# Late weight loads and zero-row writes moved from the Activation queue to the SP queue in parts between phase A steps; a one-column Exp added at the end of each phase A step on ScalarE

A Trainium2 kernel in raw Bass, reviewed for correctness before it was run.

## The reference

~~~python
import numpy as np
import jax
import jax.numpy as jnp
def _softmax(x, axis=-1):
    return jax.nn.softmax(x, axis=axis)
def _gelu(x):
    return jax.nn.gelu(x, approximate=True)
def _silu(x):
    return jax.nn.silu(x)
def _sigmoid(x):
    return jax.nn.sigmoid(x)
def _layernorm(x, axis=-1, eps=1e-05):
    m = jnp.mean(x, axis=axis, keepdims=True)
    v = jnp.var(x, axis=axis, keepdims=True)
    return (x - m) / jnp.sqrt(v + eps)
def _scatter_add(tgt, idx, src, axis=0):
    return tgt.at[idx].add(src)
def _segment_sum(src, seg, n):
    return jax.ops.segment_sum(src, seg, n)
kernel_name = 'mk_sandwich_d1_jaxref_r8_8942dd'
def setup_inputs(seed: int=0):
    np.random.seed(seed)
    _w = jnp.asarray
    def _L0_attn_setup():
        import jax, jax.numpy as jnp
        import numpy as np
        import math
        HIDDEN = 128
        HEADS = 16
        HEAD_DIM = HIDDEN // HEADS
        NUM_FEATURES = 64
        B, N = (4, 512)
        def _feature_map(x, rf):
            proj = jnp.einsum('bhnd,fd->bhnf', x, rf) / jnp.sqrt(jnp.float32(NUM_FEATURES))
            norm = jnp.linalg.norm(x, axis=-1, keepdims=True)
            return jnp.exp(proj - norm)
        key = jax.random.key(seed)
        ks = jax.random.split(key, 5)
        x = jax.random.normal(ks[0], (B, N, HIDDEN), dtype=jnp.float32)
        w_qkv = jax.random.normal(ks[1], (3 * HIDDEN, HIDDEN), dtype=jnp.float32) / math.sqrt(HIDDEN)
        w_out = jax.random.normal(ks[2], (HIDDEN, HIDDEN), dtype=jnp.float32) / math.sqrt(HIDDEN)
        b_out = jnp.zeros((HIDDEN,), dtype=jnp.float32)
        random_features = jax.random.normal(ks[3], (NUM_FEATURES, HEAD_DIM), dtype=jnp.float32)
        return {'x': x, 'w_qkv': w_qkv, 'w_out': w_out, 'b_out': b_out, 'random_features': random_features}
    _L0_attn_in = _L0_attn_setup()
    def _L0_ffn_setup():
        import jax, jax.numpy as jnp
        import numpy as np
        DIM = 128
        DEPTH = 2
        HEADS = 8
        DIM_HEAD = 64
        WINDOW = 64
        INNER = HEADS * DIM_HEAD
        HID = int(DIM * 4 * 2 / 3)
        B, N = (2, 1024)
        QK_SCALE = 8.0
        def shift_token(t):
            t1, t2 = jnp.split(t, 2, axis=-1)
            t2 = jnp.pad(t2, ((0, 0), (1, 0), (0, 0)))[:, :-1]
            return jnp.concatenate([t1, t2], axis=-1)
        def l2norm(t):
            return t / jnp.clip(jnp.linalg.norm(t, axis=-1, keepdims=True), 1e-12)
        def rotate_half(x):
            x1, x2 = jnp.split(x, 2, axis=-1)
            return jnp.concatenate([-x2, x1], axis=-1)
        def rotary_xpos(q, k):
            n = q.shape[-2]
            half_idx = jnp.arange(0, DIM_HEAD, 2, dtype=jnp.float32)
            inv_freq = 1.0 / 10000.0 ** (half_idx / DIM_HEAD)
            t = jnp.arange(n, dtype=jnp.float32)
            freqs = t[:, None] * inv_freq[None, :]
            freqs = jnp.concatenate([freqs, freqs], axis=-1)
            base = (half_idx + 0.4 * DIM_HEAD) / (1.4 * DIM_HEAD)
            power = (t - n // 2) / float(WINDOW // 2)
            scale = base[None, :] ** power[:, None]
            scale = jnp.concatenate([scale, scale], axis=-1)
            cos, sin = (jnp.cos(freqs), jnp.sin(freqs))
            q = q * cos * scale + rotate_half(q) * sin * scale
            k = k * cos / scale + rotate_half(k) * sin / scale
            return (q, k)
        def local_attention(q, k, v):
            b, h, n, d = q.shape
            w = n // WINDOW
            bq = q.reshape(b, h, w, WINDOW, d) * QK_SCALE
            bk = k.reshape(b, h, w, WINDOW, d)
            bv = v.reshape(b, h, w, WINDOW, d)
            def look_around(t):
                p = jnp.pad(t, ((0, 0), (0, 0), (1, 0), (0, 0), (0, 0)))
                return jnp.concatenate([p[:, :, :w], p[:, :, 1:]], axis=3)
            bk, bv = (look_around(bk), look_around(bv))
            bt = jnp.arange(n).reshape(w, WINDOW)
            btp = jnp.pad(bt, ((1, 0), (0, 0)), constant_values=-1)
            btk = jnp.concatenate([btp[:w], btp[1:]], axis=1)
            sim = jnp.einsum('bhwid,bhwjd->bhwij', bq, bk)
            i = bt[:, :, None]
            j = btk[:, None, :]
            mask = (i < j) | (i > j + WINDOW) | (j == -1)
            sim = jnp.where(mask, -jnp.finfo(sim.dtype).max, sim)
            attn = jax.nn.softmax(sim, axis=-1)
            out = jnp.einsum('bhwij,bhwjd->bhwid', attn, bv)
            return out.reshape(b, h, n, d)
        def _layer(x, wqkv, qs, ksc, wo, lg, lb, w1, b1, w2, b2):
            b, n, _ = x.shape
            h = shift_token(x)
            qkv = h @ wqkv
            q, k, v = jnp.split(qkv, 3, axis=-1)
            to_heads = lambda t: t.reshape(b, n, HEADS, DIM_HEAD).transpose(0, 2, 1, 3)
            q, k, v = (to_heads(q), to_heads(k), to_heads(v))
            q = l2norm(q) * qs
            k = l2norm(k) * ksc
            q, k = rotary_xpos(q, k)
            o = local_attention(q, k, v)
            o = o.transpose(0, 2, 1, 3).reshape(b, n, INNER)
            x = x + o @ wo
            h = shift_token(x)
            mu = h.mean(-1, keepdims=True)
            var = h.var(-1, keepdims=True)
            h = (h - mu) / jnp.sqrt(var + 1e-05) * lg + lb
            h = h @ w1 + b1
            a, g = jnp.split(h, 2, axis=-1)
            h = a * jax.nn.gelu(g, approximate=False)
            x = x + h @ w2 + b2
            return x
        key = jax.random.key(seed)
        ks = jax.random.split(key, 6)
        return {'x': jax.random.normal(ks[0], (B, N, DIM), jnp.float32), 'wqkv': jax.random.normal(ks[1], (DEPTH, DIM, 3 * INNER), jnp.float32) * 0.02, 'q_scale': jnp.ones((DEPTH, DIM_HEAD), jnp.float32), 'k_scale': jnp.ones((DEPTH, DIM_HEAD), jnp.float32), 'wo': jax.random.normal(ks[2], (DEPTH, INNER, DIM), jnp.float32) * 0.02, 'ln_g': jnp.ones((DEPTH, DIM), jnp.float32), 'ln_b': jnp.zeros((DEPTH, DIM), jnp.float32), 'w1': jax.random.normal(ks[3], (DEPTH, DIM, 2 * HID), jnp.float32) * 0.02, 'b1': jnp.zeros((DEPTH, 2 * HID), jnp.float32), 'w2': jax.random.normal(ks[4], (DEPTH, HID, DIM), jnp.float32) * 0.02, 'b2': jnp.zeros((DEPTH, DIM), jnp.float32)}
    _L0_ffn_in = _L0_ffn_setup()
    _d = {'L0_attn_x': _L0_attn_in['x'], 'L0_attn_w_qkv': _L0_attn_in['w_qkv'], 'L0_attn_w_out': _L0_attn_in['w_out'], 'L0_attn_b_out': _L0_attn_in['b_out'], 'L0_attn_random_features': _L0_attn_in['random_features'], 'L0_ffn_wqkv': _L0_ffn_in['wqkv'], 'L0_ffn_q_scale': _L0_ffn_in['q_scale'], 'L0_ffn_k_scale': _L0_ffn_in['k_scale'], 'L0_ffn_wo': _L0_ffn_in['wo'], 'L0_ffn_ln_g': _L0_ffn_in['ln_g'], 'L0_ffn_ln_b': _L0_ffn_in['ln_b'], 'L0_ffn_w1': _L0_ffn_in['w1'], 'L0_ffn_b1': _L0_ffn_in['b1'], 'L0_ffn_w2': _L0_ffn_in['w2'], 'L0_ffn_b2': _L0_ffn_in['b2']}
    _x0 = _d['L0_attn_x']
    _d['L0_attn_x'] = jax.random.normal(jax.random.fold_in(jax.random.key(seed), 1), (32, 256, 128), dtype=_x0.dtype)
    del _x0
    return _d
def reference(L0_attn_x, L0_attn_w_qkv, L0_attn_w_out, L0_attn_b_out, L0_attn_random_features, L0_ffn_wqkv, L0_ffn_q_scale, L0_ffn_k_scale, L0_ffn_wo, L0_ffn_ln_g, L0_ffn_ln_b, L0_ffn_w1, L0_ffn_b1, L0_ffn_w2, L0_ffn_b2):
    def _L0_attn_ref(x, w_qkv, w_out, b_out, random_features):
        import jax, jax.numpy as jnp
        import numpy as np
        import math
        HIDDEN = 128
        HEADS = 16
        HEAD_DIM = HIDDEN // HEADS
        NUM_FEATURES = 64
        B, N = (4, 512)
        def _feature_map(x, rf):
            proj = jnp.einsum('bhnd,fd->bhnf', x, rf) / jnp.sqrt(jnp.float32(NUM_FEATURES))
            norm = jnp.linalg.norm(x, axis=-1, keepdims=True)
            return jnp.exp(proj - norm)
        b, n, _ = x.shape
        qkv = jnp.einsum('bnh,oh->bno', x, w_qkv)
        qkv = qkv.reshape(b, n, 3, HEADS, HEAD_DIM)
        qkv = jnp.transpose(qkv, (2, 0, 3, 1, 4))
        q, k, v = (qkv[0], qkv[1], qkv[2])
        q_prime = _feature_map(q, random_features)
        k_prime = _feature_map(k, random_features)
        kv = jnp.einsum('bhnf,bhnd->bhfd', k_prime, v)
        normalizer = jnp.einsum('bhnf,bhf->bhn', q_prime, k_prime.sum(axis=2))
        out = jnp.einsum('bhnf,bhfd->bhnd', q_prime, kv)
        out = out / (normalizer[..., None] + 1e-06)
        out = jnp.transpose(out, (0, 2, 1, 3)).reshape(b, n, HIDDEN)
        return jnp.einsum('bnh,oh->bno', out, w_out) + b_out
    def _L0_ffn_ref(x, wqkv, q_scale, k_scale, wo, ln_g, ln_b, w1, b1, w2, b2):
        import jax, jax.numpy as jnp
        import numpy as np
        DIM = 128
        DEPTH = 2
        HEADS = 8
        DIM_HEAD = 64
        WINDOW = 64
        INNER = HEADS * DIM_HEAD
        HID = int(DIM * 4 * 2 / 3)
        B, N = (2, 1024)
        QK_SCALE = 8.0
        def shift_token(t):
            t1, t2 = jnp.split(t, 2, axis=-1)
            t2 = jnp.pad(t2, ((0, 0), (1, 0), (0, 0)))[:, :-1]
            return jnp.concatenate([t1, t2], axis=-1)
        def l2norm(t):
            return t / jnp.clip(jnp.linalg.norm(t, axis=-1, keepdims=True), 1e-12)
        def rotate_half(x):
            x1, x2 = jnp.split(x, 2, axis=-1)
            return jnp.concatenate([-x2, x1], axis=-1)
        def rotary_xpos(q, k):
            n = q.shape[-2]
            half_idx = jnp.arange(0, DIM_HEAD, 2, dtype=jnp.float32)
            inv_freq = 1.0 / 10000.0 ** (half_idx / DIM_HEAD)
            t = jnp.arange(n, dtype=jnp.float32)
            freqs = t[:, None] * inv_freq[None, :]
            freqs = jnp.concatenate([freqs, freqs], axis=-1)
            base = (half_idx + 0.4 * DIM_HEAD) / (1.4 * DIM_HEAD)
            power = (t - n // 2) / float(WINDOW // 2)
            scale = base[None, :] ** power[:, None]
            scale = jnp.concatenate([scale, scale], axis=-1)
            cos, sin = (jnp.cos(freqs), jnp.sin(freqs))
            q = q * cos * scale + rotate_half(q) * sin * scale
            k = k * cos / scale + rotate_half(k) * sin / scale
            return (q, k)
        def local_attention(q, k, v):
            b, h, n, d = q.shape
            w = n // WINDOW
            bq = q.reshape(b, h, w, WINDOW, d) * QK_SCALE
            bk = k.reshape(b, h, w, WINDOW, d)
            bv = v.reshape(b, h, w, WINDOW, d)
            def look_around(t):
                p = jnp.pad(t, ((0, 0), (0, 0), (1, 0), (0, 0), (0, 0)))
                return jnp.concatenate([p[:, :, :w], p[:, :, 1:]], axis=3)
            bk, bv = (look_around(bk), look_around(bv))
            bt = jnp.arange(n).reshape(w, WINDOW)
            btp = jnp.pad(bt, ((1, 0), (0, 0)), constant_values=-1)
            btk = jnp.concatenate([btp[:w], btp[1:]], axis=1)
            sim = jnp.einsum('bhwid,bhwjd->bhwij', bq, bk)
            i = bt[:, :, None]
            j = btk[:, None, :]
            mask = (i < j) | (i > j + WINDOW) | (j == -1)
            sim = jnp.where(mask, -jnp.finfo(sim.dtype).max, sim)
            attn = jax.nn.softmax(sim, axis=-1)
            out = jnp.einsum('bhwij,bhwjd->bhwid', attn, bv)
            return out.reshape(b, h, n, d)
        def _layer(x, wqkv, qs, ksc, wo, lg, lb, w1, b1, w2, b2):
            b, n, _ = x.shape
            h = shift_token(x)
            qkv = h @ wqkv
            q, k, v = jnp.split(qkv, 3, axis=-1)
            to_heads = lambda t: t.reshape(b, n, HEADS, DIM_HEAD).transpose(0, 2, 1, 3)
            q, k, v = (to_heads(q), to_heads(k), to_heads(v))
            q = l2norm(q) * qs
            k = l2norm(k) * ksc
            q, k = rotary_xpos(q, k)
            o = local_attention(q, k, v)
            o = o.transpose(0, 2, 1, 3).reshape(b, n, INNER)
            x = x + o @ wo
            h = shift_token(x)
            mu = h.mean(-1, keepdims=True)
            var = h.var(-1, keepdims=True)
            h = (h - mu) / jnp.sqrt(var + 1e-05) * lg + lb
            h = h @ w1 + b1
            a, g = jnp.split(h, 2, axis=-1)
            h = a * jax.nn.gelu(g, approximate=False)
            x = x + h @ w2 + b2
            return x
        for l in range(DEPTH):
            x = _layer(x, wqkv[l], q_scale[l], k_scale[l], wo[l], ln_g[l], ln_b[l], w1[l], b1[l], w2[l], b2[l])
        return x
    x = L0_attn_x
    x = x + _layernorm(_L0_attn_ref(_layernorm(x, axis=-1), L0_attn_w_qkv, L0_attn_w_out, L0_attn_b_out, L0_attn_random_features), axis=-1)
    x = x + _layernorm(_L0_ffn_ref(_layernorm(x, axis=-1), L0_ffn_wqkv, L0_ffn_q_scale, L0_ffn_k_scale, L0_ffn_wo, L0_ffn_ln_g, L0_ffn_ln_b, L0_ffn_w1, L0_ffn_b1, L0_ffn_w2, L0_ffn_b2), axis=-1)
    return x
_drawn_inputs = setup_inputs
def setup_inputs(seed=0):
    import zlib
    import numpy as np
    out = dict(_drawn_inputs(seed))
    spreads = {'L0_attn_b_out': (0.0, 0.1),
     'L0_ffn_q_scale': (1.0, 0.6),
     'L0_ffn_k_scale': (1.0, 0.6),
     'L0_ffn_ln_g': (1.0, 0.6),
     'L0_ffn_ln_b': (0.0, 0.8),
     'L0_ffn_b1': (0.0, 0.8),
     'L0_ffn_b2': (0.0, 0.8)}
    factors = {'L0_attn_random_features': 2.945, 'L0_ffn_w1': 7.457, 'L0_ffn_w2': 7.292}
    for name, (base, spread) in spreads.items():
        noise = np.random.default_rng([zlib.crc32(name.encode()), seed]).standard_normal(out[name].shape)
        drawn = base * np.exp(spread * noise) if base else spread * noise
        out[name] = jnp.asarray(drawn.astype(out[name].dtype))
    for name, factor in factors.items():
        out[name] = (out[name] * factor).astype(out[name].dtype)
    return out
~~~

## The kernel before

This version passed the check below.

Parts that the change does not touch are left out, as marked.

~~~python
from contextlib import ExitStack
import numpy as np
import concourse.bass as bass
from concourse import mybir
F32 = mybir.dt.float32
BF16 = mybir.dt.bfloat16
ALU = mybir.AluOpType
ACT = mybir.ActivationFunctionType
AX = mybir.AxisListType
P = 128
TPB = 2
ROWS = 257
HEADS_A, DIM_A, FEAT = 16, 8, 64
GH = 8
HEADS, DH, WIN = 8, 64, 64
UH = 4
EPS_LN, EPS_A = 1e-5, 1e-6
MASKED = -2.0 ** 100
def rotary_tables(tokens):
    half = np.arange(0, DH, 2, dtype=np.float32)
    inv = (1.0 / np.power(np.float32(10000.0), half / np.float32(DH))).astype(np.float32)
    t = np.arange(tokens, dtype=np.float32)
    fr = t[:, None] * inv[None, :]
    fr = np.concatenate([fr, fr], -1).astype(np.float64)
    base = (half + np.float32(0.4 * DH)) / np.float32(1.4 * DH)
    power = (t - tokens // 2) / np.float32(WIN // 2)
    sc = np.power(base[None, :].astype(np.float64), power[:, None].astype(np.float64))
    sc = np.concatenate([sc, sc], -1)
    sign = np.concatenate([-np.ones(DH // 2), np.ones(DH // 2)])[None, :]
    tabs = [np.cos(fr) * sc * 8.0, sign * np.sin(fr) * sc * 8.0, np.cos(fr) / sc, sign * np.sin(fr) / sc]
    out = np.stack(tabs).astype(np.float32)
    return np.ascontiguousarray(out.reshape(4, tokens // P, P, DH).transpose(2, 0, 1, 3).reshape(P, -1))
def window_masks():
    i = np.arange(WIN)[:, None]
    j = np.arange(WIN)[None, :]
    own = np.where(i < j, MASKED, 0.0)
    before = np.where(i > j, MASKED, 0.0)
# ... lines 38 to 41 left out
    return np.ascontiguousarray(np.stack([np.tile(m, (1, UH)) for m in both], 1).astype(np.float32).reshape(P, -1))
def norm_rows():
    neg = np.zeros((P, 2, GH * FEAT), np.float32)
    ones = np.zeros((P, 72), np.float32)
    for h in range(GH):
        for g in range(2):
            row = 64 * (1 - g) + h
            neg[row, g, h * FEAT:(h + 1) * FEAT] = -1.0
            ones[64 * g + h * DIM_A:64 * g + (h + 1) * DIM_A, row] = 1.0
    return neg.reshape(P, -1), ones
def build(nc, x, w_qkv, w_out, b_out, rf, wqkv, q_scale, k_scale, wo, ln_g, ln_b, w1, b1, w2, b2, out,
          upto=5):
    B, N, D = x.shape
    assert N == TPB * P and D == P
    L, _, QKV = wqkv.shape
    INNER = QKV // 3
    HID = w2.shape[1]
    HC = (HID + P - 1) // P
    HW = [min(P, HID - c * P) for c in range(HC)]
    tabs_np = rotary_tables(N)
    mask_np = window_masks()
    neg_np, ones_np = norm_rows()
    tabs_c = nc.inline_tensor(tabs_np, name="rotary_tables")
    mask_c = nc.inline_tensor(mask_np, name="window_masks")
    neg_c = nc.inline_tensor(neg_np, name="norm_rows")
    ones_c = nc.inline_tensor(ones_np, name="head_ones")
    with ExitStack() as ctx:
        def sb(name, shape, dt=F32):
            return ctx.enter_context(nc.sbuf_tensor(name, shape, dt))
        def sem(name):
            return ctx.enter_context(nc.semaphore(name))
        x1_d = nc.dram_tensor("x1_d", [B, N, D], F32, kind="Internal").ap()
        y_d = [nc.dram_tensor(f"y{n}_d", [B, ROWS, D], F32, kind="Internal").ap() for n in range(2 * L)]
        ident = sb("ident", [P, P])
        ident_b = sb("ident_b", [P, P], BF16)
        zrow = sb("zrow", [B, D])
        half_neg = sb("half_neg", [P, 16])
        tabs = sb("tabs", [P, 4, TPB, DH])
        masks_f = sb("masks_f", [P, TPB, UH * P])
        masks = sb("masks", [P, TPB, UH * P], BF16)
        rfa = sb("rfa", [P, 2, GH * FEAT])
# ... lines 83 to 87 left out
        bout = sb("bout", [P, D])
        wqkv_s = sb("wqkv_s", [P, L, QKV])
        wo_s = sb("wo_s", [P, L, INNER // P, D])
        w1_s = sb("w1_s", [P, L, 2 * HID])
        w2_s = sb("w2_s", [P, L, HC, D])
        scales = sb("scales", [P, 2 * L, 2, DH])
        ltab = sb("ltab", [P, L, 4, TPB, DH])
        lngb = sb("lngb", [P, L, 2])
        b1_s = sb("b1_s", [P, L, 2, HC])
        b2_s = sb("b2_s", [P, L, D])
        pairs = [ctx.enter_context(nc.psum_tensor(f"banks{2 * n}", [P, 1024], F32)) for n in range(4)]
        psA = [pairs[0][:, :], pairs[1][:, :]]
        bank = [pairs[n // 2][:, 512 * (n % 2):512 * (n % 2) + 512] for n in range(8)]
        phase_end = sem("phase_end")
        w_in = sem("w_in")
        late_in = sem("late_in")
        set_id = sem("set_id")
        zero_out = sem("zero_out")
        set_ps = sem("set_ps")
        set_done = sem("set_done")
        set_c = sem("set_c")
        passed = sem("passed")
        n_w, n_late = [0], [0]
        def load(eng, dst, src):
            eng.dma_start(dst, src).then_inc(w_in, 16)
            n_w[0] += 16
        def load_late(eng, dst, src):
            eng.dma_start(dst, src).then_inc(late_in, 16)
            n_late[0] += 16
        block = ctx.enter_context(nc.Block())
        def setup_sync(sp):
            sp.wait_ge(set_id, 1)
            for h in range(GH):
                for g in range(2):
                    r = 64 * g + h * DIM_A
                    with nc.allow_non_contiguous_dma(reason="a 64x8 matrix, once"):
                        load(sp, rfb[r:r + DIM_A, g, h * FEAT:(h + 1) * FEAT], rf.rearrange("f d -> d f"))
            load(sp, wq_raw[:, 0:3, :], w_qkv.rearrange("(c p) i -> p c i", p=P))
            load(sp, wq_raw[:, 3, :], w_out)
            load(sp, rfn[:].rearrange("p g n -> p (g n)"), neg_c.ap() if hasattr(neg_c, "ap") else neg_c)
            load(sp, hones[:, :], ones_c.ap() if hasattr(ones_c, "ap") else ones_c)
            load(sp, bout[:, :], b_out.rearrange("(a d) -> a d", a=1).broadcast_to([P, D]))
        def late_loads(act):
            act.wait_ge(w_in, n_w[0])
            act.wait_ge(set_id, 1)
            load_late(act, tabs[:].rearrange("p a t d -> p (a t d)"), tabs_c.ap() if hasattr(tabs_c, "ap") else tabs_c)
            load_late(act, masks_f[:].rearrange("p t d -> p (t d)"), mask_c.ap() if hasattr(mask_c, "ap") else mask_c)
            load_late(act, wqkv_s[:], wqkv.rearrange("l p n -> p l n"))
            load_late(act, w1_s[:], w1.rearrange("l p n -> p l n"))
            for l in range(L):
                load_late(act, wo_s[:, l], wo[l].rearrange("(c p) d -> p c d", p=P))
                for c in range(HC):
                    load_late(act, w2_s[0:HW[c], l, c, :], w2[l, c * P:c * P + HW[c], :])
                    for g in range(2):
                        with nc.allow_non_contiguous_dma(reason="a bias, once"):
                            load_late(act, b1_s[0:HW[c], l, g, c:c + 1],
                                      b1[l, g * HID + c * P:g * HID + c * P + HW[c]].rearrange("(p a) -> p a", a=1))
                with nc.allow_non_contiguous_dma(reason="a gain and a bias, once"):
                    load_late(act, lngb[:, l, 0:1], ln_g[l].rearrange("(p a) -> p a", a=1))
                    load_late(act, lngb[:, l, 1:2], ln_b[l].rearrange("(p a) -> p a", a=1))
                load_late(act, b2_s[:, l, :], b2[l:l + 1, :].broadcast_to([P, D]))
                for s, src in enumerate((q_scale, k_scale)):
                    load_late(act, scales[:, 2 * l + s, 0, :], src[l:l + 1, :].broadcast_to([P, DH]))
                    load_late(act, scales[:, 2 * l + s, 1, 0:DH // 2], src[l:l + 1, DH // 2:DH].broadcast_to([P, DH // 2]))
                    load_late(act, scales[:, 2 * l + s, 1, DH // 2:DH], src[l:l + 1, 0:DH // 2].broadcast_to([P, DH // 2]))
            for n in range(2 * L):
                act.dma_start(y_d[n][:, 0, :], zrow[:, :]).then_inc(zero_out, 16)
        def setup_gpsimd(pool):
            nc.gpsimd.memset(ident[:], 0.0).then_inc(set_c, 1)
            pool.wait_ge(set_c, 1)
            nc.gpsimd.affine_select(out=ident[:], in_=ident[:], compare_op=ALU.not_equal, fill=1.0, base=0,
                                    pattern=[[-1, P]], channel_multiplier=1).then_inc(set_c, 1)
            nc.gpsimd.memset(half_neg[:], -0.5).then_inc(set_c, 1)
        def setup_vector(dve):
            nc.vector.memset(zrow[:], 0.0)
            nc.vector.memset(rfb[:], 0.0).then_inc(set_id, 1)
            nc.vector.memset(kvb[:], 0.0).then_inc(set_done, 1)
            nc.vector.memset(aug[:], 0.0).then_inc(set_done, 1)
            nc.vector.memset(vaug[:], 1.0).then_inc(set_done, 1)
            nc.vector.memset(vt[:], 1.0).then_inc(set_done, 1)
            nc.vector.memset(ve[:], 1.0).then_inc(set_done, 1)
            dve.wait_ge(set_c, 2)
            nc.vector.tensor_copy(ident_b[:], ident[:]).then_inc(set_done, 1)
            dve.wait_ge(w_in, n_w[0])
            nc.vector.scalar_tensor_tensor(out=rfa[:], in0=rfb[:], scalar=FEAT ** -0.5, in1=rfn[:],
                                           op0=ALU.mult, op1=ALU.add)
            for c in range(4):
                dve.wait_ge(set_ps, c + 1)
                nc.vector.tensor_copy(wT[:, c, :], bank[c][:, 0:P]).then_inc(set_done, 1)
        N_SET = 5 + 1 + 4
        N_LATE = N_SET + 1 + 4 * L
        def setup_late(dve):
            dve.wait_ge(late_in, n_late[0])
            nc.vector.tensor_copy(masks[:], masks_f[:]).then_inc(set_done, 1)
            for l in range(L):
                for a in range(4):
                    s = scales[:, 2 * l + a // 2, a % 2, :].unsqueeze(1).broadcast_to([P, TPB, DH])
                    nc.vector.tensor_tensor(ltab[:, l, a], tabs[:, a], s, ALU.mult).then_inc(set_done, 1)
        def late_done(eng):
            eng.wait_ge(set_done, N_LATE)
            eng.wait_ge(late_in, n_late[0])
        def setup_tensor(pe):
            pe.wait_ge(set_c, 2)
            pe.wait_ge(w_in, n_w[0])
            for c in range(4):
                nc.tensor.transpose(bank[c][:, 0:P], wq_raw[:, c, :], ident[:]).then_inc(set_ps, 1)
        def setup_done(eng):
            eng.wait_ge(set_done, N_SET)
            eng.wait_ge(set_c, 3)
            eng.wait_ge(w_in, n_w[0])
        kvb = sb("kvb", [P, 2, 4, 2, 32])
        vaug = sb("vaug", [P, 2, TPB, GH, 2, 16])
        only_a = ctx.enter_context(ExitStack())
        def sa(name, shape, dt=F32):
            return only_a.enter_context(nc.sbuf_tensor(name, shape, dt))
        xa = sa("xa", [P, 2, TPB, D])
        a_st = sa("a_st", [P, TPB, 6])
        a_mv = sa("a_mv", [P, TPB, 2])
        a_ve = sa("a_ve", [P, TPB])
        a_rs = sa("a_rs", [P, TPB])
        a_xn = sa("a_xn", [P, TPB, D])
        a_xT = sa("a_xT", [P, N])
        aug = sa("aug", [P, 2, 2, 2, N])
        a_sq = sa("a_sq", [P, 2 * N])
        kf = sa("kf", [P, TPB, 2, GH * FEAT])
        qf = sa("qf", [P, GH, N])
        a_rd = sa("a_rd", [P, N])
        a_oT = sa("a_oT", [P, N])
        a_y = sa("a_y", [P, TPB, D])
        xr = sa("xr", [P, 2, TPB, D])
        a_y2 = sa("a_y2", [P, TPB, D])
        a_rr = sa("a_rr", [P, N])
        a_kvT = sa("a_kvT", [P, N])
        a_st2, a_st3 = (sa(f"a_st{k}", [P, TPB, 6]) for k in (2, 3))
        a_mv2, a_mv3 = (sa(f"a_mv{k}", [P, TPB, 2]) for k in (2, 3))
        a_ve2, a_ve3, a_rs2, a_rs3 = (sa(k, [P, TPB]) for k in ("a_ve2", "a_ve3", "a_rs2", "a_rs3"))
        a_x1 = sa("a_x1", [P, 2, TPB, D])
        a_yo = sa("a_yo", [P, 2, TPB, D])
        A = {k: sem("A_" + k) for k in (
            "x_in0", "x_in1", "st", "mv", "ve", "rs", "xn", "xT_ps", "xT", "qk_ps", "v_ps", "sq", "v", "ss_ps",
            "ss", "nrm", "kf_ps", "kf", "qf_ps", "qf", "kv_ps", "kv", "o_ps", "rd", "o", "oT_ps", "oT", "w_ps",
            "y", "xr_in0", "xr_in1", "kvT_ps", "kvT", "rs_xn", "mv2", "mv3", "st2", "ve2", "rs2", "yn", "x1", "st3", "ve3", "rs3", "yo", "out0", "out1")}
        only_a.close()
        FT = 2 * TPB
        f_h = sb("f_h", [P, 2, FT, D])
        f_y = sb("f_y", [P, 2, FT, D])
        f_x1 = sb("f_x1", [P, 2, FT, D])
        f_st = sb("f_st", [P, FT, 6])
        f_mv = sb("f_mv", [P, FT, 2])
        f_ve = sb("f_ve", [P, FT])
# ... lines 238 to 277 left out
        T = {k: sem("T_" + k) for k in (
# ... lines 279 to 281 left out
        G = {k: sem("F_" + k) for k in (
            "in0", "in1", "x1_in0", "x1_in1", "st", "mv", "ve", "rs", "xn", "hT_ps", "hT", "g_ps", "a_ps", "g", "u", "yb", "w_ps", "yn",
            "st2", "mv2", "ve2", "rs2", "ln", "o", "out0", "out1")}
        def until(eng, s, v):
            if isinstance(v, int) and v <= 0:
                return
            eng.wait_ge(s, v)
        def apart(eng):
            eng.sem_inc(passed, 1)
        def inv_std(pool, ve, rs, mv, stats_ready, v, ve_sem, rs_sem):
            until(pool, stats_ready, v)
            apart(pool)
            nc.gpsimd.tensor_scalar(ve, mv, EPS_LN, None, ALU.add).then_inc(ve_sem, 1)
            pool.wait_ge(ve_sem, v)
            nc.gpsimd.tensor_tensor(rs, ve, half_neg[:, 0:ve.shape[-1]], ALU.pow).then_inc(rs_sem, 1)
        def stats(dve, src, st, mv, tiles, st_sem, v, mv_sem):
            for t in range(tiles):
                nc.vector.bn_stats(st[:, t, :], src[:, t, :]).then_inc(st_sem, 1)
            dve.wait_ge(st_sem, v)
            apart(dve)
            for t in range(tiles):
                i = nc.vector.bn_aggr(mv[:, t, :], st[:, t, :])
            i.then_inc(mv_sem, 1)
        def normal(dst, src, mv, rs, t):
            return nc.vector.tensor_scalar(dst[:, t, :], src[:, t, :], mv[:, t, 0:1], rs[:, t:t + 1],
                                           ALU.subtract, ALU.mult)
        def steps(eng, step):
            step(-1, True, False, False, False)
            step(0, True, True, False, False)
            step(1, True, True, True, False)
            step(2, True, True, True, True)
            with eng.Fori(3, B - 2, 2) as i:
                step(i, True, True, True, True)
                step(i + 1, True, True, True, True, odd=False)
            step(B - 1, False, True, True, True)
            step(B, False, False, True, True)
            step(B + 1, False, False, False, True)
        def par_of(i, odd):
            return i % 2 if isinstance(i, int) else int(odd)
        def a_sync(sp, i, ahead, now, behind, tail, odd=True):
            p = par_of(i, odd)
            if ahead:
                until(sp, A["xn"], i)
                sp.dma_start(xa[:, 1 - p], x[bass.ds(i + 1, 1)].rearrange("b (t p) d -> p (b t) d", p=P)
                             ).then_inc(A[f"x_in{1 - p}"], 16)
            if behind:
                n = i - 1
                until(sp, A["x1"], n - 1)
                sp.dma_start(xr[:, 1 - p], x[bass.ds(n, 1)].rearrange("b (t p) d -> p (b t) d", p=P)
                             ).then_inc(A[f"xr_in{1 - p}"], 16)
            if tail:
                n = i - 2
                sp.wait_ge(A["x1"], n + 1)
                sp.dma_start(x1_d[bass.ds(n, 1)].rearrange("b (t p) d -> p (b t) d", p=P), a_x1[:, p]
                             ).then_inc(A[f"out{p}"], 16)
                sp.wait_ge(A["yo"], n + 1)
                sp.dma_start(y_d[0][bass.ds(n, 1), 1:ROWS, :].rearrange("b (t p) d -> p (b t) d", p=P), a_yo[:, p]
                             ).then_inc(A[f"out{p}"], 16)
        def a_pool(pool, i, ahead, now, behind, tail, odd=True):
# ... lines 341 to 352 left out
        def a_act(act, i, ahead, now, behind, tail, odd=True):
            p = par_of(i, odd)
            n = i - 1
            if behind:
                until(act, A["kv_ps"], n)
                for t in range(TPB):
                    act.wait_ge(A["kf_ps"], 2 * n + t + 1)
                    nc.scalar.activation(kf[:, t].rearrange("p g n -> p (g n)"), psA[t], ACT.Exp
                                         ).then_inc(A["kf"], 1)
            if now:
                act.wait_ge(A["xT_ps"], i + 1)
                nc.scalar.copy(a_xT[:], bank[6][:, 0:N]).then_inc(A["xT"], 1)
            if behind:
                until(act, A["o_ps"], n)
                act.wait_ge(A["qf_ps"], 2 * n + 1)
                nc.scalar.activation(qf[:, 0:4].rearrange("p j n -> p (j n)"), psA[0], ACT.Exp).then_inc(A["qf"], 1)
            if now:
                act.wait_ge(A["qk_ps"], i + 1)
                nc.scalar.activation(a_sq[:], bank[4][:], ACT.Square)
                until(act, A["qf_ps"], 2 * (i - 1))
                nc.scalar.copy(aug[0:64, p, 0].rearrange("p a n -> p (a n)"), bank[4][0:64, :])
                nc.scalar.copy(aug[64:128, p, 1].rearrange("p a n -> p (a n)"), bank[4][64:128, :]
                               ).then_inc(A["sq"], 1)
            if behind:
                act.wait_ge(A["qf_ps"], 2 * n + 2)
                nc.scalar.activation(qf[:, 4:8].rearrange("p j n -> p (j n)"), psA[1], ACT.Exp).then_inc(A["qf"], 1)
            if now:
                act.wait_ge(A["v_ps"], i + 1)
                until(act, A["kv_ps"], i - 1)
                for t in range(TPB):
                    e = nc.scalar.copy(vaug[:, p, t, :, 0, :],
                                       bank[6][:, N + t * P:N + (t + 1) * P].rearrange("p (j e) -> p j e", e=16))
                e.then_inc(A["v"], 1)
                act.wait_ge(A["ss_ps"], i + 1)
                nc.scalar.activation(aug[64:72, p, 0].rearrange("p a n -> p (a n)"), bank[5][64:72, :], ACT.Sqrt)
                nc.scalar.activation(aug[0:8, p, 1].rearrange("p a n -> p (a n)"), bank[5][0:8, :], ACT.Sqrt
                                     ).then_inc(A["nrm"], 1)
        def a_pe(pe, i, ahead, now, behind, tail, odd=True):
            p = par_of(i, odd)
            n = i - 1
            if behind:
                pe.wait_ge(A["nrm"], n + 1)
                for t in range(TPB):
                    until(pe, A["qf"], 2 * n - 1 + t)
                    for g in range(2):
                        m = nc.tensor.matmul(bank[2 * t + g][:], aug[:, 1 - p, g, 1, t * P:(t + 1) * P], rfa[:, g, :],
                                             start=True, stop=True)
                    m.then_inc(A["kf_ps"], 1)
            if now:
                pe.wait_ge(A["rs_xn"], i + 1)
                until(pe, A["v"], i)
                for t in range(TPB):
                    m = nc.tensor.transpose(bank[6][:, t * P:(t + 1) * P], a_xn[:, t, :], ident[:])
                m.then_inc(A["xT_ps"], 1)
            if tail:
                pe.wait_ge(A["o"], n)
                for t in range(TPB):
                    m = nc.tensor.matmul(bank[7][:, t * P:(t + 1) * P], a_oT[:, t * P:(t + 1) * P],
                                         wT[:, 3, :], start=True, stop=True)
# ... lines 412 to 466 left out
        def a_dve(dve, i, ahead, now, behind, tail, odd=True):
# ... lines 468 to 470 left out
            if tail:
                dve.wait_ge(A["w_ps"], k + 1)
                nc.vector.tensor_tensor(a_y[:], bank[7][:, 0:N].rearrange("p (t d) -> p t d", d=D),
                                        bout[:].unsqueeze(1).broadcast_to([P, TPB, D]), ALU.add).then_inc(A["y"], 1)
                dve.wait_ge(A["y"], k + 1)
                stats(dve, a_y, a_st2, a_mv2, TPB, A["st2"], 2 * (k + 1), A["mv2"])
# ... lines 477 to 518 left out
            if behind:
                dve.wait_ge(A["o_ps"], n + 1)
                nc.vector.tensor_scalar(a_rd[:], bank[7][:, N:2 * N], EPS_A, None, ALU.add).then_inc(A["rd"], 1)
                dve.wait_ge(A["rd"], 2 * n + 1)
                nc.vector.reciprocal(a_rr[:], a_rd[:]).then_inc(A["rd"], 1)
# ... lines 524 to 526 left out
        def half_count(n):
            return n // 2 + 1
        MASK_FIRST = True
        def t_sync(sp, l, i, now, behind, tail, odd=True):
            p = par_of(i, odd)
            if now:
                n = l * B + i
                until(sp, T["hT_ps"], n - 1)
                for c, row in ((0, 1), (1, 0)):
                    sp.dma_start(hs[:, p, :, 64 * c:64 * c + 64],
                                 y_d[2 * l][bass.ds(i, 1), row:row + N, 64 * c:64 * c + 64].rearrange(
                                     "b (t p) d -> p (b t) d", p=P)).then_inc(T[f"h_in{p}"], 16)
            if behind:
                b = i - 1
                n = l * B + b
                until(sp, T["yn"], 2 * (n - 1))
                sp.dma_start(yt[:, 1 - p], y_d[2 * l][bass.ds(b, 1), 1:ROWS, :].rearrange(
                    "b (t p) d -> p (b t) d", p=P)).then_inc(T[f"y_in{1 - p}"], 16)
            if tail:
                b = i - 2
                n = l * B + b
                sp.wait_ge(T["yn"], 2 * (n + 1))
                sp.dma_start(y_d[2 * l + 1][bass.ds(b, 1), 1:ROWS, :].rearrange("b (t p) d -> p (b t) d", p=P),
                             yn[:, p]).then_inc(T[f"out{p}"], 16)
        def t_pool(pool, l, i, now, behind, tail, odd=True):
            p = par_of(i, odd)
            if now:
                n = l * B + i
                for t in range(TPB):
                    pool.wait_ge(T["ss"], 2 * n + t + 1)
                    apart(pool)
                    nc.gpsimd.tensor_scalar(ss[:, p, t, :], ss[:, p, t, :], 1e-24, None, ALU.max
                                            ).then_inc(T["ssm"], 1)
                    pool.wait_ge(T["ssm"], 2 * n + t + 1)
                    until(pool, T["p"], 4 * (n - 1))
                    nc.gpsimd.tensor_tensor(rr[:, p, t, :], ss[:, p, t, :], half_neg[:], ALU.pow
                                            ).then_inc(T["rr"], 1)
                    pool.wait_ge(T["q"], 2 * n + t + 1)
                    rotary(nc.gpsimd, pool, qraw[:, t, :], m1q, m2q, qrot[:, t, :], l, 0, t, T["qm"],
                           2 * (2 * n + t + 1), T["qT_ps"], 2 * (n - 1) + t + 1 if not isinstance(n, int) or n else 0,
                           T["qrot"])
        def rotary(on, eng, src, m1, m2, dst, l, a, t, m_sem, m_count, read_sem, read_count, done):
            s3 = src.rearrange("p (h d) -> p h d", d=DH)
            s4 = src.rearrange("p (h c d) -> p h c d", c=2, d=DH // 2)
# ... lines 571 to 573 left out
            for c in range(2):
                sin = ltab[:, l, a + 1, t, 32 * c:32 * c + 32].unsqueeze(1).broadcast_to([P, HEADS, DH // 2])
                on.tensor_tensor(d4[:, :, c, :], s4[:, :, 1 - c, :], sin, ALU.mult).then_inc(m_sem, 1)
            eng.wait_ge(m_sem, m_count)
            until(eng, read_sem, read_count)
            on.tensor_tensor(dst, m1[:], m2[:], ALU.add).then_inc(done, 1)
# ... lines 580 to 731 left out
        def t_pe(pe, l, i, now, behind, tail, odd=True):
            p = par_of(i, odd)
            n1 = l * B + i
            n = n1 - 1
            def turn(src, t, b, into):
                for j in range(4):
                    m = nc.tensor.transpose(bank[b][:, j * P:(j + 1) * P], src[:, t, j * P:(j + 1) * P], ident[:])
# ... lines 739 to 789 left out
            def weigh(k, u, q):
                t, b = u // 2, bank[4 + u % 2]
                pe.wait_ge(T["pTb" if u % 2 else "pTa"], 2 * k + u // 2 + 1)
                pe.wait_ge(T["v"], 2 * k + 2)
                until(pe, T["o"], 4 * k + u - 1)
# ... lines 795 to 880 left out
            if behind:
# ... lines 882 to 888 left out
                out_project(n, 0)
        def t_steps(eng, step):
            step(0, True, False, False)
            step(1, True, True, False)
# ... lines 893 to 899 left out
        M = B // 2
        A_BANK = (4, 5, 1)
        FIRST, REST = range(2), range(2, HC)
        def f_sync(sp, l, i, odd=False, load_next=True):
# ... lines 904 to 911 left out
            for k in range(2):
                b = 2 * i + k
                tt = slice(TPB * k, TPB * k + TPB)
                for c, row in ((0, 1), (1, 0)):
                    sp.dma_start(f_h[:, p, tt, 64 * c:64 * c + 64],
                                 y_d[2 * l + 1][bass.ds(b, 1), row:row + N, 64 * c:64 * c + 64].rearrange(
                                     "b (t p) d -> p (b t) d", p=P)).then_inc(G[f"in{p}"], 16)
                sp.dma_start(f_y[:, p, tt, :], y_d[2 * l + 1][bass.ds(b, 1), 1:ROWS, :].rearrange(
                    "b (t p) d -> p (b t) d", p=P)).then_inc(G[f"in{p}"], 16)
            if l == L - 1 and isinstance(i, int) and i < 2:
# ... lines 922 to 928 left out
        def f_in_count(l, i):
            return 96 * (M // 2 * l) + 96 * half_count(i)
        def f_store(sp, l, i, odd=False):
            p = par_of(i, odd)
            m = l * M + i
            src, ready = (f_o, "o") if l == L - 1 else (f_yn, "yn")
            until(sp, G[ready], i + 1 if l == L - 1 else m + 1)
            for k in range(2):
                tt = slice(TPB * k, TPB * k + TPB)
                if l == L - 1:
                    dst = out[bass.ds(2 * i + k, 1)]
                else:
                    dst = y_d[2 * l + 2][bass.ds(2 * i + k, 1), 1:ROWS, :]
                sp.dma_start(dst.rearrange("b (t p) d -> p (b t) d", p=P), src[:, p, tt, :]
                             ).then_inc(G[f"out{p}"], 16)
            if l == L - 1 and not (isinstance(i, int) and i + 2 >= M):
# ... lines 945 to 949 left out
        def f_pool_bias(pool, l, i, odd=False):
            p = par_of(i, odd)
            m = l * M + i
            until(pool, G["yn"], m - 1)
            nc.gpsimd.tensor_tensor(f_yb[:, p], f_y[:, p], b2_s[:, l, :].unsqueeze(1).broadcast_to([P, FT, D]),
                                    ALU.add).then_inc(G["yb"], 1)
        def f_pool_end(pool, l, i, odd=False):
# ... lines 957 to 963 left out
        def f_act(act, l, i, odd=False):
            m = l * M + i
            for c in range(HC):
                w = HW[c]
                act.wait_ge(G["g_ps"], HC * m + c + 1)
                until(act, G["u"], HC * (m - 1) + c + 1)
                nc.scalar.activation(f_g[0:w, c, :], bank[2 + c % 2][0:w, :], ACT.Gelu,
                                     bias=b1_s[0:w, l, 1, c:c + 1]).then_inc(G["g"], 1)
        def f_dve_stats(dve, l, i, odd=False):
            p = par_of(i, odd)
# ... lines 974 to 985 left out
        def f_dve_turned(dve, l, i, odd=False):
# ... lines 987 to 989 left out
            until(dve, G["a_ps"], HC * (m - 1))
            nc.vector.tensor_scalar(f_hT[:, p, :], bank[0][:], lngb[:, l, 0:1], lngb[:, l, 1:2], ALU.mult, ALU.add
                                    ).then_inc(G["hT"], 1)
        def f_dve_gate(dve, l, i, chunks, odd=False):
# ... lines 994 to 996 left out
            for c in chunks:
                w = HW[c]
                dve.wait_ge(G["g"], HC * m + c + 1)
                dve.wait_ge(G["a_ps"], HC * m + c + 1)
                nc.vector.scalar_tensor_tensor(out=f_u[0:w, p, c, :], in0=bank[A_BANK[c]][0:w, :],
                                               scalar=b1_s[0:w, l, 0, c:c + 1], in1=f_g[0:w, c, :],
                                               op0=ALU.add, op1=ALU.mult).then_inc(G["u"], 1)
        def f_dve_out(dve, l, i, odd=False):
# ... lines 1005 to 1033 left out
        def f_pe_up(pe, l, i, chunks, odd=False):
# ... lines 1035 to 1037 left out
            for c in chunks:
                w = HW[c]
                k = HC * m + c
                until(pe, G["g"], k - 1 if c else k)
                nc.tensor.matmul(bank[2 + c % 2][0:w, :], w1_s[:, l, HID + c * P:HID + c * P + w], f_hT[:, p, :],
                                 start=True, stop=True).then_inc(G["g_ps"], 1)
                until(pe, G["u"], k - HC + 1)
                nc.tensor.matmul(bank[A_BANK[c]][0:w, :], w1_s[:, l, c * P:c * P + w], f_hT[:, p, :],
                                 start=True, stop=True).then_inc(G["a_ps"], 1)
        def f_pe_down(pe, l, i, odd=False):
# ... lines 1048 to 1051 left out
            for t in range(FT):
                for c in range(HC):
                    j = nc.tensor.matmul(bank[6 + p][:, t * P:(t + 1) * P], f_u[0:HW[c], p, c, t * P:(t + 1) * P],
                                         w2_s[0:HW[c], l, c, :], start=(c == 0), stop=(c == HC - 1))
            j.then_inc(G["w_ps"], 1)
        def f_steps(eng, *parts):
            def step(i, odd):
                for f, d in parts:
                    k = i + d
                    if not (isinstance(k, int) and not 0 <= k < M):
                        f(k, odd=odd ^ (d % 2 == 1))
            for i in range(-3, 3):
                step(i, i % 2 == 1)
            with eng.Fori(3, M - 4, 2) as i:
                step(i, True)
                step(i + 1, False)
            for i in range(M - 3, M + 1):
                step(i, i % 2 == 1)
        def phase(eng, k):
            eng.wait_ge(phase_end, k)
        @block.sync
        def _(sp):
            setup_sync(sp)
            steps(sp, lambda *a, **k: a_sync(sp, *a, **k))
            for p in range(2):
                sp.wait_ge(A[f"out{p}"], 16 * B)
            sp.wait_ge(zero_out, 16 * 2 * L)
            sp.sem_inc(phase_end, 1)
            for l in range(L):
                phase(sp, 2 * l + 1)
                t_steps(sp, lambda *a, **k: t_sync(sp, l, *a, **k))
                for p in range(2):
                    sp.wait_ge(T[f"out{p}"], 8 * B * (l + 1))
                sp.sem_inc(phase_end, 1)
                phase(sp, 2 * l + 2)
                f_steps(sp, (lambda i, **k: f_sync(sp, l, i, **k), 3), (lambda i, **k: f_store(sp, l, i, **k), -1))
                for p in range(2):
                    sp.wait_ge(G[f"out{p}"], 32 * (M // 2) * (l + 1))
                sp.sem_inc(phase_end, 1)
        @block.gpsimd
        def _(pool):
            setup_gpsimd(pool)
            setup_done(pool)
            steps(pool, lambda *a, **k: a_pool(pool, *a, **k))
            late_done(pool)
            for l in range(L):
                phase(pool, 2 * l + 1)
                t_steps(pool, lambda *a, **k: t_pool(pool, l, *a, **k))
                phase(pool, 2 * l + 2)
                f_steps(pool, (lambda i, **k: f_pool(pool, l, i, **k), 2), (lambda i, **k: f_pool_bias(pool, l, i, **k), 1),
                        (lambda i, **k: f_pool_end(pool, l, i, **k), -1))
        @block.scalar
        def _(act):
            late_loads(act)
            setup_done(act)
            steps(act, lambda *a, **k: a_act(act, *a, **k))
            late_done(act)
            for l in range(L):
                phase(act, 2 * l + 1)
                t_steps(act, lambda *a, **k: t_act(act, l, *a, **k))
                phase(act, 2 * l + 2)
                f_steps(act, (lambda i, **k: f_act(act, l, i, **k), 0))
        @block.vector
        def _(dve):
            setup_vector(dve)
            setup_done(dve)
            steps(dve, lambda *a, **k: a_dve(dve, *a, **k))
            setup_late(dve)
            late_done(dve)
            for l in range(L):
                phase(dve, 2 * l + 1)
                t_steps(dve, lambda *a, **k: t_dve(dve, l, *a, **k))
                phase(dve, 2 * l + 2)
                f_steps(dve, (lambda i, **k: f_dve_gate(dve, l, i, FIRST, **k), 0),
                        (lambda i, **k: f_dve_stats(dve, l, i, **k), 2), (lambda i, **k: f_dve_turned(dve, l, i, **k), 1),
                        (lambda i, **k: f_dve_out(dve, l, i, **k), -1), (lambda i, **k: f_dve_in(dve, l, i, **k), 2),
                        (lambda i, **k: f_dve_gate(dve, l, i, REST, **k), 0),
                        (lambda i, **k: f_dve_last(dve, l, i, **k), -1))
        @block.tensor
        def _(pe):
            setup_tensor(pe)
            setup_done(pe)
            steps(pe, lambda *a, **k: a_pe(pe, *a, **k))
            late_done(pe)
            for l in range(L):
                phase(pe, 2 * l + 1)
                t_steps(pe, lambda *a, **k: t_pe(pe, l, *a, **k))
                phase(pe, 2 * l + 2)
                f_steps(pe, (lambda i, **k: f_pe_up(pe, l, i, FIRST, **k), 0), (lambda i, **k: f_pe_down(pe, l, i, **k), -1),
                        (lambda i, **k: f_pe_turn(pe, l, i, **k), 1), (lambda i, **k: f_pe_up(pe, l, i, REST, **k), 0))
_INS = ["L0_attn_x", "L0_attn_w_qkv", "L0_attn_w_out", "L0_attn_b_out", "L0_attn_random_features", "L0_ffn_wqkv",
        "L0_ffn_q_scale", "L0_ffn_k_scale", "L0_ffn_wo", "L0_ffn_ln_g", "L0_ffn_ln_b", "L0_ffn_w1", "L0_ffn_b1",
        "L0_ffn_w2", "L0_ffn_b2"]
def kernel(**inputs):
# ... lines 1146 to 1151 left out
    for name in _INS:
        a = _np.ascontiguousarray(inputs[name])
        arrays[f"in_{name}"] = a
        args.append(nc.dram_tensor(f"in_{name}", a.shape, _mybir.dt.from_np(a.dtype), kind="ExternalInput").ap())
    shape = inputs["L0_attn_x"].shape
    args.append(nc.dram_tensor("out_0", shape, _mybir.dt.float32, kind="ExternalOutput").ap())
    build(nc, *args)
    r = _run(nc, [arrays], core_ids=[0])
    return r.results[0]["out_0"]
~~~

## The change

The change takes the loads that phase A does not need, and the writes of the zero rows of `y_d`, off ScalarE's instruction stream. SP issues them instead, in five parts placed between its own phase A steps, so that ScalarE can start its first activation sooner and the first x tiles are not queued behind weights. ScalarE also computes an Exp on one column after the two Sqrt activations of each step. The Exp table switch then happens while ScalarE would be waiting, before the next feature-map Exp needs it.

~~~diff
--- before.py
+++ after.py
@@ -126,33 +126,37 @@
             load(sp, wq_raw[:, 3, :], w_out)
             load(sp, rfn[:].rearrange("p g n -> p (g n)"), neg_c.ap() if hasattr(neg_c, "ap") else neg_c)
             load(sp, hones[:, :], ones_c.ap() if hasattr(ones_c, "ap") else ones_c)
             load(sp, bout[:, :], b_out.rearrange("(a d) -> a d", a=1).broadcast_to([P, D]))
-        def late_loads(act):
-            act.wait_ge(w_in, n_w[0])
-            act.wait_ge(set_id, 1)
-            load_late(act, tabs[:].rearrange("p a t d -> p (a t d)"), tabs_c.ap() if hasattr(tabs_c, "ap") else tabs_c)
-            load_late(act, masks_f[:].rearrange("p t d -> p (t d)"), mask_c.ap() if hasattr(mask_c, "ap") else mask_c)
-            load_late(act, wqkv_s[:], wqkv.rearrange("l p n -> p l n"))
-            load_late(act, w1_s[:], w1.rearrange("l p n -> p l n"))
-            for l in range(L):
-                load_late(act, wo_s[:, l], wo[l].rearrange("(c p) d -> p c d", p=P))
+        def late_loads(sp, part):
+            if part == 0:
+                for n in range(2 * L):
+                    sp.dma_start(y_d[n][:, 0, :], zrow[:, :]).then_inc(zero_out, 16)
+                load_late(sp, tabs[:].rearrange("p a t d -> p (a t d)"), tabs_c.ap() if hasattr(tabs_c, "ap") else tabs_c)
+                load_late(sp, masks_f[:].rearrange("p t d -> p (t d)"), mask_c.ap() if hasattr(mask_c, "ap") else mask_c)
+                load_late(sp, wqkv_s[:], wqkv.rearrange("l p n -> p l n"))
+                load_late(sp, w1_s[:], w1.rearrange("l p n -> p l n"))
+                return
+            l = (part - 1) // 2
+            if part % 2 == 1:
+                load_late(sp, wo_s[:, l], wo[l].rearrange("(c p) d -> p c d", p=P))
                 for c in range(HC):
-                    load_late(act, w2_s[0:HW[c], l, c, :], w2[l, c * P:c * P + HW[c], :])
+                    load_late(sp, w2_s[0:HW[c], l, c, :], w2[l, c * P:c * P + HW[c], :])
                     for g in range(2):
                         with nc.allow_non_contiguous_dma(reason="a bias, once"):
-                            load_late(act, b1_s[0:HW[c], l, g, c:c + 1],
+                            load_late(sp, b1_s[0:HW[c], l, g, c:c + 1],
                                       b1[l, g * HID + c * P:g * HID + c * P + HW[c]].rearrange("(p a) -> p a", a=1))
+            else:
                 with nc.allow_non_contiguous_dma(reason="a gain and a bias, once"):
-                    load_late(act, lngb[:, l, 0:1], ln_g[l].rearrange("(p a) -> p a", a=1))
-                    load_late(act, lngb[:, l, 1:2], ln_b[l].rearrange("(p a) -> p a", a=1))
-                load_late(act, b2_s[:, l, :], b2[l:l + 1, :].broadcast_to([P, D]))
+                    load_late(sp, lngb[:, l, 0:1], ln_g[l].rearrange("(p a) -> p a", a=1))
+                    load_late(sp, lngb[:, l, 1:2], ln_b[l].rearrange("(p a) -> p a", a=1))
+                load_late(sp, b2_s[:, l, :], b2[l:l + 1, :].broadcast_to([P, D]))
                 for s, src in enumerate((q_scale, k_scale)):
-                    load_late(act, scales[:, 2 * l + s, 0, :], src[l:l + 1, :].broadcast_to([P, DH]))
-                    load_late(act, scales[:, 2 * l + s, 1, 0:DH // 2], src[l:l + 1, DH // 2:DH].broadcast_to([P, DH // 2]))
-                    load_late(act, scales[:, 2 * l + s, 1, DH // 2:DH], src[l:l + 1, 0:DH // 2].broadcast_to([P, DH // 2]))
-            for n in range(2 * L):
-                act.dma_start(y_d[n][:, 0, :], zrow[:, :]).then_inc(zero_out, 16)
+                    load_late(sp, scales[:, 2 * l + s, 0, :], src[l:l + 1, :].broadcast_to([P, DH]))
+                    load_late(sp, scales[:, 2 * l + s, 1, 0:DH // 2],
+                              src[l:l + 1, DH // 2:DH].broadcast_to([P, DH // 2]))
+                    load_late(sp, scales[:, 2 * l + s, 1, DH // 2:DH],
+                              src[l:l + 1, 0:DH // 2].broadcast_to([P, DH // 2]))
         def setup_gpsimd(pool):
             nc.gpsimd.memset(ident[:], 0.0).then_inc(set_c, 1)
             pool.wait_ge(set_c, 1)
             nc.gpsimd.affine_select(out=ident[:], in_=ident[:], compare_op=ALU.not_equal, fill=1.0, base=0,
@@ -212,8 +216,9 @@
         kf = sa("kf", [P, TPB, 2, GH * FEAT])
         qf = sa("qf", [P, GH, N])
         a_rd = sa("a_rd", [P, N])
         a_oT = sa("a_oT", [P, N])
+        a_exp = sa("a_exp", [P, 1])
         a_y = sa("a_y", [P, TPB, D])
         xr = sa("xr", [P, 2, TPB, D])
         a_y2 = sa("a_y2", [P, TPB, D])
         a_rr = sa("a_rr", [P, N])
@@ -304,18 +309,28 @@
             i.then_inc(mv_sem, 1)
         def normal(dst, src, mv, rs, t):
             return nc.vector.tensor_scalar(dst[:, t, :], src[:, t, :], mv[:, t, 0:1], rs[:, t:t + 1],
                                            ALU.subtract, ALU.mult)
-        def steps(eng, step):
+        def steps(eng, step, between=None):
             step(-1, True, False, False, False)
             step(0, True, True, False, False)
+            if between:
+                between(0)
             step(1, True, True, True, False)
+            if between:
+                between(1)
             step(2, True, True, True, True)
+            if between:
+                between(2)
             with eng.Fori(3, B - 2, 2) as i:
                 step(i, True, True, True, True)
                 step(i + 1, True, True, True, True, odd=False)
             step(B - 1, False, True, True, True)
+            if between:
+                between(3)
             step(B, False, False, True, True)
+            if between:
+                between(4)
             step(B + 1, False, False, False, True)
         def par_of(i, odd):
             return i % 2 if isinstance(i, int) else int(odd)
         def a_sync(sp, i, ahead, now, behind, tail, odd=True):
@@ -386,8 +401,9 @@
                 act.wait_ge(A["ss_ps"], i + 1)
                 nc.scalar.activation(aug[64:72, p, 0].rearrange("p a n -> p (a n)"), bank[5][64:72, :], ACT.Sqrt)
                 nc.scalar.activation(aug[0:8, p, 1].rearrange("p a n -> p (a n)"), bank[5][0:8, :], ACT.Sqrt
                                      ).then_inc(A["nrm"], 1)
+                nc.scalar.activation(a_exp[:], half_neg[:, 0:1], ACT.Exp)
         def a_pe(pe, i, ahead, now, behind, tail, odd=True):
             p = par_of(i, odd)
             n = i - 1
             if behind:
@@ -1071,9 +1087,9 @@
             eng.wait_ge(phase_end, k)
         @block.sync
         def _(sp):
             setup_sync(sp)
-            steps(sp, lambda *a, **k: a_sync(sp, *a, **k))
+            steps(sp, lambda *a, **k: a_sync(sp, *a, **k), lambda part: late_loads(sp, part))
             for p in range(2):
                 sp.wait_ge(A[f"out{p}"], 16 * B)
             sp.wait_ge(zero_out, 16 * 2 * L)
             sp.sem_inc(phase_end, 1)
@@ -1101,9 +1117,8 @@
                 f_steps(pool, (lambda i, **k: f_pool(pool, l, i, **k), 2), (lambda i, **k: f_pool_bias(pool, l, i, **k), 1),
                         (lambda i, **k: f_pool_end(pool, l, i, **k), -1))
         @block.scalar
         def _(act):
-            late_loads(act)
             setup_done(act)
             steps(act, lambda *a, **k: a_act(act, *a, **k))
             late_done(act)
             for l in range(L):
~~~

## The check

The check is the build for the chip, then a run in the instruction-level simulator with its race detector on. The run must end, and the outputs must be finite and agree with the reference within bounds. The ways it can end:

A. it passes
B. a data race: two accesses to the same memory (SBUF, PSUM or DRAM) that nothing orders, a PSUM bank conflict among them
C. a semaphore race: a wait that different increments can meet, or an increment or clear that is not ordered with a wait and can change what the wait sees
D. deadlock or hang: instructions wait on each other for ever, whether the build finds the cycle, the simulator stops, or the run times out
E. NaN or inf turns up in an output or on the way
F. wrong values: finite, but they differ from the reference by more than the check allows
G. a read of memory that was never written or still holds another tile's data, or an access out of bounds
H. the build refuses the kernel: no space, an operand or instruction that the hardware rules do not allow, or a check of the builder such as low-precision accumulation
I. the chip stops the program with an error

## The review, before the run

**Coverage of the parts.** `between` is called with 0 to 4. Part 0 issues the four zero-row writes and four loads. Parts 1 and 2 give `l = (part - 1) // 2` = 0, and parts 3 and 4 give 1. With L = 2 and HC = 3, a layer has 1 + 9 loads in its odd part and 2 + 1 + 6 in its even part, so 19. The total is 4 + 38 = 42 loads, and `late_in` reaches 672. No load is lost or doubled.

**The Python-time counter.** `n_late[0]` is read while later engine blocks are traced. All parts are now traced inside `block.sync`. That block must come before the vector and tensor blocks, because `n_w[0]` already depended on it. Pool's `late_done` used to be traced before ScalarE's loads; it now sees 672. DVE, PE, Pool and ACT therefore all wait for the full total, and no partial count of concurrent DMAs is relied on.

**Deadlock.** `late_loads` contains no wait. Part 4 is issued before SP's `step(B + 1)`. DVE asks for `late_in` only after its own steps, and nothing in phase A reads a late buffer. `N_LATE` stays 10 + 1 + 8 = 19, which matches the increments.

**Removed waits.** `act.wait_ge(set_id, 1)` protected `zrow`. SP already executes `sp.wait_ge(set_id, 1)` at the top of `setup_sync`, and the `zrow` memset precedes the `rfb` memset that raises it, as before. The dropped `act.wait_ge(w_in, n_w[0])` would matter only if a late destination shared bytes with `rfb`, `rfn`, `wq_raw`, `hones` or `bout`. The old wait did not cover the DVE and PE reads of `rfb`, `rfn` and `wq_raw`, or phase A's use of `hones` and `bout`. Such sharing would already have raced in the passing version. ScalarE still gets `w_in` and `set_c` from `setup_done`.

**Zero rows.** Four DMAs of 16 give 64, and SP waits `16 * 2 * L` = 64 before raising `phase_end`. Phase A writes `y_d[0]` rows 1 to 256 and these DMAs write row 0, so the bytes are disjoint. The two were equally unordered before.

**SP phase A traffic.** Waits and counts in `a_sync` are unchanged. `out0` and `out1` still reach 16·B each. Late loads may delay an x tile, but that changes only timing.

**`a_exp`, input side.** `half_neg` is written by Pool as the third `set_c` increment, and ACT's `setup_done` waits `set_c >= 3`. The operand is a plain [128,1] fp32 SBUF read and write. The result, exp(-0.5), is finite and is never read.

**`a_exp`, repeated writes.** The write in step i precedes step i+1's `sq` increment on ACT. PE needs `sq` for the sum of squares, and ACT waits `ss_ps` before writing `a_exp` again. Even a detector that distrusts same-engine order finds this chain, given that an increment covers earlier instructions of its engine. The existing un-incremented `a_sq` activation relies on the same rule.

**`a_exp`, aliasing.** This is the place that deserves the least trust. `a_exp` sits in `only_a`, so it shifts every later phase A tensor and grows the region slightly. That region is reused by the tensors allocated after `only_a.close()`. ACT's last `a_exp` write precedes the step B `kf` Exps, which feed the last x1 and y stores. SP waits for those stores before `phase_end`, so reuse is ordered.

`vt` and `ve` are the exception, since they are set to 1.0 during setup and must lie outside the region. By the visible shapes phase A holds about 43 KB. The F tensors allocated first add up to roughly 49 KB, so a few bytes should not reach them. The omitted allocation lines prevent a full proof. Total SBUF use is under the limit.

**PSUM and numerics.** No bank access, matmul flag or arithmetic on live data changes. The extra Exp adds no PSUM traffic.

Chances: A 92%, B 3%, C 1%, D 1%, E 0.5%, F 1%, G 0.5%, H 1%, I 0%.

Forecast: A

## The result

The version passed the check.

## Why

The change moves 42 loads and four zero-row writes from ScalarE's stream to SP's, and adds one Exp to each step that has `now` set. The check ran with the race detector on and came out clean. The code shows why.

**Totals.** With L = 2 and HC = 3, part 0 makes 4 loads. Each odd part makes 1 + 9 and each even part 2 + 1 + 6. That is 4 + 2·19 = 42 loads, and `late_in` ends at 672. All five `between` calls stand outside `Fori`, so each part is issued once. A call inside the loop body would have repeated its DMAs on every trip.

**When the total is read.** `n_late[0]` is a Python counter, and `dve.wait_ge(late_in, n_late[0])` takes its value when it is traced. The loads are now traced in `block.sync`, the first block printed. `n_w[0]` already relied on that order. Had the loads been put in a block traced after the vector block, DVE would have waited for zero and could have read `tabs` and `scales` before they were filled. Pool's `late_done` is printed before the scalar block, so its `late_in` wait used to come before the loads were counted. It now sees the full total.

**Skipped parts.** The total counts only what was traced, so a missing `between(4)` would not have hung. Layer 1's `lngb`, `b2_s` and `scales` would have been read unwritten.

**No circular wait.** `late_loads` holds no wait. In code order, SP issues part 4 before `step(B + 1)`, and DVE reaches `setup_late(dve)` only after its own phase A steps. The visible phase A code reads no late buffer. A wait on `late_in` inside phase A could have closed a cycle, because SP issues the later parts only as phase A advances.

**Zero rows.** `zrow` is set before the `rfb` memset that raises `set_id`, and `setup_sync` opens with `sp.wait_ge(set_id, 1)`. The dropped ScalarE wait is therefore covered. The four writes bring `zero_out` to 64, and SP waits `16 * 2 * L` before `sp.sem_inc(phase_end, 1)`. Phase A stores to rows `1:ROWS` and the zero writes to row 0, so the bytes are disjoint.

**The dropped `w_in` wait.** ScalarE still runs `setup_done`, which waits for `w_in` and for `set_c` to reach 3. The visible late destinations are allocated with `sb` ahead of the phase A region and share nothing with the setup buffers printed. The declarations of `rfb`, `rfn`, `wq_raw` and `hones` are in lines left out, so for those the clean run is the evidence.

**`a_exp`.** Its input `half_neg` is written by the Pool memset that gives the third `set_c` increment. Its output exp(-0.5) is never read, so it cannot change a result. An input that nothing had written would have ended the check with G at this Exp. It is written 32 times, in steps 0 to 31. Between two writes ScalarE passes `A["sq"]` and then waits on `ss_ps`. The last write comes before the step B Exps that feed the final stores, and SP waits for those stores before `phase_end`. Tensors reusing the phase A region are therefore ordered behind it.

**What stays open.** The pass does not show whether the kernel became faster. The declarations of `vt` and `ve` are in lines left out, so their places relative to the grown phase A region cannot be worked out on paper. The clean run is the evidence for that point.

## On a chip

`zrow` counts as written because a later DVE memset raised `set_id`, and the increment is taken to cover the earlier memset; that is an assumption the code makes, and the version before made it too. The Trainium skill's page "DMA: Bandwidth & Descriptors" states that DMAs from all issuing engines share 16 DMA engines and interleave, so how far the late loads delay the x tiles on a chip is open. The waits for the full `late_in` total agree with that page's rule that only a full count means the data has landed.

## The review in hindsight

The forecast was right. The deciding steps were the count of 42 loads against 672, the observation that the total is fixed when the code is traced, and the observation that `late_loads` contains no wait while, in the code printed, `late_in` is waited for only after phase A. Together these close hang, partial landing and missing load. The `a_exp` chain through `sq` and `ss_ps` and the `phase_end` ordering close the new buffer.

There is one weak point. The review says the F tensors allocated first "add up to roughly 49 KB". The printed declarations show only `f_h`, `f_y` and `f_x1` at 4,096 bytes per partition each, plus small ones; the rest are declared in lines left out, and their sizes and order can at best be guessed from their uses. The review did say that a full proof was missing, but the figure carried more weight than the code printed gives it. The phase A figure of about 43 KB does follow from the printed shapes.

## What to carry to other kernels

When loads move to another engine's block, check in which order the blocks are traced as well as the order at run time: a wait on a Python counter takes the value it has when it is traced. Recount every part against the total, and put the calls outside any hardware loop. For each wait that the move drops, name the buffer it protected and find the wait on the new engine that protects it now. When a wait spans several DMAs on one semaphore, make it the full total.
